# A change to a kernel

A Trainium2 kernel in raw Bass. Each change is traced through the code before it is run; then its result is given, and at the end why.

## The inputs

From the reference program:

~~~python
kernel_name = 'mk_metaformer_d1_conv_nchw512_r4_29a44b'
_drawn_inputs = setup_inputs
def setup_inputs(seed: int=0):
    np.random.seed(seed)
    _w = jnp.asarray
    def _rec_inputs():
        import jax
        import jax.numpy as jnp
        _gk = jax.random.key(seed)
        x = -0.0003482 + 1 * jax.random.normal(jax.random.fold_in(_gk, 1), (4, 128, 24, 24), jnp.float32)
        return x
    x = _rec_inputs()
    def _L0_conv_setup():
        import jax, jax.numpy as jnp
        import numpy as np
        HEADS = 8
        DIM = 128
        SCALE = (DIM // HEADS) ** (-0.5)
        key = jax.random.key(seed)
        k1, k2, k3, k4 = jax.random.split(key, 4)
        B, C, H, W = (4, DIM, 24, 24)
        x = jax.random.normal(k1, (B, C, H, W), dtype=jnp.float32)
        w_qkv = jax.random.normal(k2, (3 * DIM, DIM), dtype=jnp.float32) * DIM ** (-0.5)
        w_out = jax.random.normal(k3, (DIM, DIM), dtype=jnp.float32) * DIM ** (-0.5)
        b_out = jax.random.normal(k4, (DIM,), dtype=jnp.float32) * 0.01
        return {'x': x, 'w_qkv': w_qkv, 'w_out': w_out, 'b_out': b_out}
    _L0_conv_all = _L0_conv_setup()
    _L0_conv_in = {k: v for k, v in _L0_conv_all.items() if k in ('w_qkv', 'w_out', 'b_out')}
    del _L0_conv_all
    def _L0_ffn_setup():
        import jax, jax.numpy as jnp
        import numpy as np
        K = 2
        key = jax.random.key(seed)
        k1, k2, k3, k4 = jax.random.split(key, 4)
        B, L, D, H, E = (8, 256, 128, 256, 16)
        x = jax.random.normal(k1, (B, L, D), dtype=jnp.float32)
        W_gate = jax.random.normal(k2, (D, E), dtype=jnp.float32) * 0.02
        W1 = jax.random.normal(k3, (E, D, H), dtype=jnp.float32) * 0.02
        W2 = jax.random.normal(k4, (E, H, D), dtype=jnp.float32) * 0.02
        return {'x': x, 'W_gate': W_gate, 'W1': W1, 'W2': W2}
    _L0_ffn_all = _L0_ffn_setup()
    _L0_ffn_in = {k: v for k, v in _L0_ffn_all.items() if k in ('W_gate', 'W1', 'W2')}
    del _L0_ffn_all
    return {'x': x, 'L0_conv_w_qkv': _L0_conv_in['w_qkv'], 'L0_conv_w_out': _L0_conv_in['w_out'], 'L0_conv_b_out': _L0_conv_in['b_out'], 'L0_ffn_W_gate': _L0_ffn_in['W_gate'], 'L0_ffn_W1': _L0_ffn_in['W1'], 'L0_ffn_W2': _L0_ffn_in['W2']}
def setup_inputs(seed=0):
    import zlib
    import numpy as np
    out = dict(_drawn_inputs(seed))
    spreads = {}
    factors = {'L0_conv_b_out': 5.786, 'L0_ffn_W_gate': 8.0, 'L0_ffn_W1': 8.0, 'L0_ffn_W2': 8.0}
    for name, (base, spread) in spreads.items():
        noise = np.random.default_rng([zlib.crc32(name.encode()), seed]).standard_normal(out[name].shape)
        drawn = base * np.exp(spread * noise) if base else spread * noise
        out[name] = jnp.asarray(drawn.astype(out[name].dtype))
    for name, factor in factors.items():
        out[name] = (out[name] * factor).astype(out[name].dtype)
    return out
~~~

## The kernel

This version passes the check below. Parts that the changes do not touch are left out, as marked.

~~~python
from contextlib import ExitStack
import numpy as np
import concourse.bass as bass
from concourse import mybir
F32 = mybir.dt.float32
BF16 = mybir.dt.bfloat16
I32 = mybir.dt.int32
U32 = mybir.dt.uint32
ALU = mybir.AluOpType
ACT = mybir.ActivationFunctionType
AX = mybir.AxisListType
P = 128
B, C, H, W = 4, 128, 24, 24
HEADS = 8
HD = C // HEADS
SCALE = HD ** -0.5
E = 16
HID = 256
NHALF = HID // P
EPS_C = 1e-6
EPS_T = 1e-5
TOK = B * H * W
RG = 4
WP = 32
GT = RG * W
NG = 3
CT = NG * GT
CR = NG * RG
NCH = TOK // CT
HF = 2
HQ = HEADS // HF
NP = HEADS // 2
TOPK = 2
TS = 128
CAP = TOK + TS
RW = C + 4
ID, GATE = C, C + 1
NT = (TOPK * TOK + E * (TS - 1)) // TS + 1
AHEAD = 4
NTAB = NT + AHEAD
YROWS = TOPK * TOK
SKIP = 8192
def build(nc, x, w_qkv, w_out, b_out, w_gate, w1, w2, out):
    x_v = x.rearrange("b c h w -> c b (h w)")
    out_v = out.rearrange("b c h w -> c b (h w)")
    slots = nc.dram_tensor("slots", (E * CAP, RW), F32, kind="Internal").ap()
    y_rows = nc.dram_tensor("y_rows", (YROWS, C), F32, kind="Internal").ap()
    ctx = ExitStack()
    with ctx:
        def sb(name, shape, dt=F32):
            return ctx.enter_context(nc.sbuf_tensor(name, shape, dt))
        def sem(name):
            return ctx.enter_context(nc.semaphore(name))
# ... lines 54 to 58 left out
        bo = sb("bo", [P, 1])
        wg = sb("wg", [P, E])
        wgc = sb("wgc", [P, E])
        w1_sb = sb("w1_sb", [P, E * HID])
        w2_sb = sb("w2_sb", [P, E * NHALF * C])
        ident = sb("ident", [P, P])
        cmat = sb("cmat", [P, P])
        avg = sb("avg", [P, P])
# ... lines 67 to 73 left out
        ebase = sb("ebase", [P, E])
        ids = sb("ids", [GT, TOPK, NG])
        chunk_step = sb("chunk_step", [GT, TOPK, NG])
        carrier = sb("carrier", [1, 1])
        zero_c = sb("zero_c", [P, 1])
        eps_c = sb("eps_c", [P, 1])
        eps_t = sb("eps_t", [P, 1])
# ... lines 81 to 120 left out
        destf = sb("destf", [GT, TOPK * NG])
        dest = [sb(f"dest{i}", [GT, TOPK * NG], U32) for i in range(2)]
        rg = sb("rg", [GT, NG])
        iota_t = sb("iota_t", [P, NTAB])
        iota_p = sb("iota_p", [P, 1])
        cnt = sb("cnt", [P, E])
        nt_i = sb("nt_i", [P, E], I32)
        nt_f = sb("nt_f", [P, E])
        ct_f = sb("ct_f", [P, E])
        one_e = sb("one_e", [P, E])
        past = sb("past", [P, NTAB, E + 1])
        tw = sb("tw", [P, NTAB, E])
        first = sb("first", [P, NTAB])
        c_t = sb("c_t", [P, NTAB])
        e_t = sb("e_t", [P, NTAB])
        j128 = sb("j128", [P, NTAB])
        start = sb("start", [P, NTAB])
        skip = sb("skip", [P, NTAB])
        e_c = sb("e_c", [P, NTAB])
        rowoff = sb("rowoff", [P, NTAB], I32)
        woff = sb("woff", [P, NTAB], I32)
        xs = [sb(f"xs{i}", [P, RW]) for i in range(AHEAD)]
        xT = [sb(f"xT{i}", [P, TS]) for i in range(2)]
        h_sb = [sb(f"h_sb{i}", [P, HID]) for i in range(2)]
        hT = [sb(f"hT{i}", [P, HID]) for i in range(2)]
        y_sb = [sb(f"y_sb{i}", [P, C]) for i in range(AHEAD)]
        ret = [sb(f"ret{i}", [P, 1], U32) for i in range(AHEAD)]
        NY = TOK // P
        FB = 4
        YB = [(m, min(m + FB, NY)) for m in range(0, NY, FB)]
# ... lines 151 to 153 left out
        ps = ctx.enter_context(nc.psum_tensor("ps", [P, 8 * 512], F32))
        def bank(i, n=512, p=P):
            return ps[0:p, i * 512:i * 512 + n]
        XC_K, VAR_Q, S0, AV0, V_B, PJ_B, TR_B, RT_B = 0, 1, 2, 4, 4, 5, 6, 7
        LG = ps[0:GT, RT_B * 512:RT_B * 512 + NG * E]
        POS = ps[0:GT, RT_B * 512 + 64:RT_B * 512 + 64 + NG * E]
        CNT = ps[0:P, RT_B * 512 + 128:RT_B * 512 + 128 + E]
# ... lines 161 to 164 left out
        s_cst = sem("s_cst")
        s_cstv = sem("s_cstv")
        s_free = sem("s_free")
        s_carrier = sem("s_carrier")
        s_masks = sem("s_masks")
        s_xin = [sem(f"s_xin{i}") for i in range(2)]
        s_win = sem("s_win")
        s_w1 = sem("s_w1")
        s_w2 = sem("s_w2")
        s_pre = sem("s_pre")
        s_wtp = sem("s_wtp")
        s_wt = sem("s_wt")
# ... lines 177 to 180 left out
        s_xn = sem("s_xn")
        s_qp = sem("s_qp")
        s_kp = sem("s_kp")
        s_q = sem("s_q")
# ... lines 185 to 188 left out
        s_sub = sem("s_sub")
# ... lines 190 to 193 left out
        s_o = sem("s_o")
        s_pj = sem("s_pj")
        s_t = sem("s_t")
# ... lines 197 to 205 left out
        s_pb = sem("s_pb")
        s_macc = sem("s_macc")
        s_meta = sem("s_meta")
        s_scat = [sem(f"s_scat{i}") for i in range(2)]
        s_cnt = sem("s_cnt")
        s_tab = sem("s_tab")
        s_ld = [sem(f"s_ld{i}") for i in range(AHEAD)]
        s_trx = sem("s_trx")
        s_xT = sem("s_xT")
        s_h = sem("s_h")
        s_g = sem("s_g")
        s_th = sem("s_th")
        s_hT = sem("s_hT")
        s_yp = sem("s_yp")
        s_y = sem("s_y")
        s_ret = sem("s_ret")
        s_ysc = [sem(f"s_ysc{i}") for i in range(AHEAD)]
        s_yk = [sem(f"s_yk{i}") for i in range(len(YB))]
        s_ys = sem("s_ys")
        s_yt = sem("s_yt")
# ... lines 226 to 231 left out
        NCST = 12
        CREDIT = 1
        TPI = 2
        FPI = AHEAD
        block = ctx.enter_context(nc.Block())
        @block.sync
        def _(sp):
            sp.dma_start(wqkv_sb[:, :, :], w_qkv.rearrange("(a o) c -> o a c", a=3)).then_inc(s_win, 16)
            sp.dma_start(x_sb[:, 0:TOK // B], x_v[:, 0, :]).then_inc(s_xin[0], 16)
            sp.dma_start(wout_sb[:, :], w_out).then_inc(s_win, 16)
            sp.dma_start(bo[:, :], b_out.rearrange("(c a) -> c a", a=1)).then_inc(s_win, 16)
            sp.dma_start(wg[:, :], w_gate).then_inc(s_win, 16)
            sp.dma_start(x_sb[:, TOK // B:].rearrange("c (b n) -> c b n", b=B - 1),
                         x_v[:, 1:, :]).then_inc(s_xin[1], 16)
            sp.wait_ge(s_cstv, 2)
            sp.dma_start(slots.rearrange("(e p) w -> p e w", e=E)[0:TS, :, :],
                         pad_rows[:, :].unsqueeze(1).broadcast_to([P, E, RW])).then_inc(s_pre, 16)
            sp.sem_inc(s_free, TPI)
            with sp.Fori(0, NCH // TPI) as i:
                for c in range(TPI):
                    sp.wait_ge(s_scat[c], i * (16 * TOPK * NG) + 16 * TOPK * NG)
                    sp.sem_inc(s_free, 1)
            sp.wait_ge(s_tab, 1)
            sp.wait_ge(s_pre, 16)
            sp.wait_ge(s_scat[0], 16 * TOPK * NG * NCH // 2)
            sp.wait_ge(s_scat[1], 16 * TOPK * NG * NCH // 2)
            for u in range(AHEAD):
                off = sp.value_load(rowoff[0:1, u:u + 1], min_val=0, max_val=E * CAP - TS)
                sp.dma_start(xs[u][:, :], slots[bass.DynSlice(off, TS), :]).then_inc(s_ld[u], 16)
            with sp.Fori(0, NT // FPI) as i:
                for u in range(FPI):
                    t = i * FPI + u
                    off = sp.value_load(rowoff[0:1, bass.DynSlice(t + AHEAD, 1)], min_val=0, max_val=E * CAP - TS)
                    sp.wait_ge(s_trx, t + 1 + CREDIT)
                    sp.wait_ge(s_ret, t + 1 + CREDIT)
                    sp.wait_ge(s_y, t + 1 + CREDIT)
                    sp.dma_start(xs[u][:, :], slots[bass.DynSlice(off, TS), :]).then_inc(s_ld[u], 16)
            for u in range(AHEAD):
                sp.wait_ge(s_ysc[u], 16 * (NT // FPI))
                sp.wait_ge(s_ld[u], 16 * (NT // FPI + 1))
            y_v = y_rows.rearrange("(k n p) d -> p k n d", k=TOPK, p=P)
            for b, (n0, n1) in enumerate(YB):
                for k in range(TOPK):
                    sp.dma_start(yk[:, k, n0 * C:n1 * C].rearrange("p (n d) -> p n d", d=C),
                                 y_v[:, k, n0:n1, :]).then_inc(s_yk[b], 16)
            for b in range(B):
                sp.wait_ge(s_fin, -(-(b + 1) * (TOK // B) // (FB * P)))
                sp.dma_start(out_v[:, b, :], fin[:, b * (TOK // B):(b + 1) * (TOK // B)]).then_inc(s_out, 16)
            sp.wait_ge(s_out, 16 * B)
        @block.gpsimd
        def _(pool):
            g = nc.gpsimd
            for free in (s_ids, s_carrier):
                pool.sem_inc(free, CREDIT)
            g.memset(chunk_step[:, :, :], float(CT))
            g.memset(ident[:, :], 0.0).then_inc(s_cst, 1)
            g.memset(tri[:, :], 0.0).then_inc(s_cst, 1)
            g.memset(hmask[:, :], 1.0).then_inc(s_cst, 1)
            pool.wait_ge(s_cst, 3)
            g.affine_select(out=ident[:, :], in_=ident[:, :], compare_op=ALU.not_equal, fill=1.0,
                            base=0, pattern=[[-1, P]], channel_multiplier=1).then_inc(s_cst, 1)
            g.affine_select(out=tri[:, :], in_=tri[:, :], compare_op=ALU.is_ge, fill=1.0,
                            base=0, pattern=[[-1, GT]], channel_multiplier=1).then_inc(s_cst, 1)
            g.affine_select(out=hmask[:, :], in_=hmask[:, :], compare_op=ALU.is_ge, fill=0.0,
                            base=0, pattern=[[-HD, HEADS]], channel_multiplier=1).then_inc(s_cst, 1)
            pool.wait_ge(s_cst, 6)
            g.affine_select(out=hmask[:, :], in_=hmask[:, :], compare_op=ALU.is_ge, fill=0.0,
                            base=HD - 1, pattern=[[HD, HEADS]], channel_multiplier=-1).then_inc(s_cst, 1)
            exact = dict(allow_small_or_imprecise_dtypes=True)
            g.iota(iota_e[:, :], pattern=[[1, E]], base=0, channel_multiplier=0, **exact).then_inc(s_cst, 1)
            g.iota(ebase[:, :], pattern=[[CAP, E]], base=0, channel_multiplier=0, **exact).then_inc(s_cst, 1)
            g.iota(ids[:, :, :], pattern=[[TOK, TOPK], [GT, NG]], base=0, channel_multiplier=1,
                   **exact).then_inc(s_cst, 1)
            g.iota(iota_t[:, :], pattern=[[1, NTAB]], base=0, channel_multiplier=0, **exact).then_inc(s_cst, 1)
            g.iota(iota_p[:, :], pattern=[[0, 1]], base=0, channel_multiplier=1, **exact).then_inc(s_cst, 1)
            pool.wait_ge(s_pre, 16)
            with pool.Fori(0, NCH // TPI) as i:
                for c in range(TPI):
                    n = i * TPI + c
                    pool.wait_ge(s_rows, n + 1 + CREDIT)
                    pool.wait_ge(s_meta, n + 1)
                    g.tensor_tensor(ids[:, :, :], ids[:, :, :], chunk_step[:, :, :], ALU.add).then_inc(s_ids, 1)
                    for k in range(TOPK):
                        for gr in range(NG):
                            g.indirect_dma_start(
                                out=slots[:, :],
                                out_offset=bass.IndirectOffsetOnAxis(
                                    ap=dest[c][:, k * NG + gr:k * NG + gr + 1], axis=0),
                                in_=rows[c][:, k, gr, :], in_offset=None).then_inc(s_scat[c], 16)
            with pool.Fori(0, NT // FPI) as i:
                for u in range(FPI):
                    t = i * FPI + u
                    pool.wait_ge(s_y, t + 1 + CREDIT)
                    pool.wait_ge(s_ret, t + 1 + CREDIT)
                    pool.wait_ge(s_carrier, t + CREDIT)
                    g.tensor_tensor(carrier[:, :], zero_c[0:1, :], zero_c[0:1, :], ALU.add).then_inc(s_carrier, 1)
                    g.indirect_dma_start(
                        out=y_rows[:, :],
                        out_offset=bass.IndirectOffsetOnAxis(ap=ret[u][:, 0:1], axis=0),
                        in_=y_sb[u][:, :], in_offset=None,
                        bounds_check=YROWS - 1, oob_is_err=False).then_inc(s_ysc[u], 16)
        @block.scalar
        def _(act):
            a = nc.scalar
            for free in (s_km, s_rows, s_gx):
                act.sem_inc(free, CREDIT)
            act.dma_start(w1_sb[:, :].rearrange("d (e h) -> d e h", e=E),
                          w1.rearrange("e d h -> d e h")).then_inc(s_w1, 16)
            act.dma_start(w2_sb[:, :].rearrange("p (e f d) -> p e f d", e=E, f=NHALF),
                          w2.rearrange("e (f p) d -> p e f d", f=NHALF)).then_inc(s_w2, 16)
            act.preload_act_table_set("natural_log_exp_and_others")
            act.wait_ge(s_cst, NCST)
            act.wait_ge(s_wtp, 1)
            a.activation(wT[:, :, :], bank(1).rearrange("p (a c) -> p a c", a=4), ACT.Copy).then_inc(s_wt, 1)
            act.wait_ge(s_wtp, 2)
            a.activation(wgc[:, :], bank(0, E), ACT.Copy).then_inc(s_wt, 1)
            def norm_q_k_v(n, c):
                act.wait_ge(s_km, n + CREDIT)
                act.wait_ge(s_xc, n + 1)
                a.activation(sq[c][:, :], bank(XC_K, CT), ACT.Square).then_inc(s_sq, 1)
            def channel_rstd(n):
                act.wait_ge(s_var, n + 1)
                act.wait_ge(s_xn, n + CREDIT)
                a.activation(lnv[:, :], bank(VAR_Q, CT), ACT.Ln, bias=eps_c[:, 0:1]).then_inc(s_lnv, 1)
                act.wait_ge(s_lnv, n + 1)
                a.activation(rstd[:, :], lnv[:, :], ACT.Exp, scale=-0.5).then_inc(s_rs, 1)
            def token_rstd(n):
                act.wait_ge(s_bmv, n + 1)
                a.activation(lnv2[:, :], bmv[:, :, 1], ACT.Ln, bias=eps_t[0:GT, 0:1]).then_inc(s_lnv2, 1)
                act.wait_ge(s_lnv2, n + 1)
                a.activation(rstd2[:, :], lnv2[:, :], ACT.Exp, scale=-0.5).then_inc(s_rs2, 1)
# ... lines 363 to 368 left out
            def values(n, c):
                act.wait_ge(s_vp, n + 1)
                a.activation(vs[c][:, :], bank(V_B, NG * C), ACT.Copy).then_inc(s_vs, 1)
            def exps(n, c):
                act.wait_ge(s_sub, n + 1 + CREDIT)
                a.activation(ex[c][:, :, 0:W], es[c][:, :, :], ACT.Exp).then_inc(s_e, 1)
            def first_heads(n, c):
                act.wait_ge(s_av, n + 1)
                a.activation(av0[:, :].rearrange("p (r n) -> p r n", r=RG), av_view[:, :, 0, :], ACT.Identity,
                             bias=zero_c[:, 0:1], scale=pmask[:, 0:1]).then_inc(s_av0, 1)
            def keep_t(n, c):
                act.wait_ge(s_t, n + 1 + CREDIT)
                a.activation(t_sb[:, bass.ds(n * CT, CT)], tc[c][:, :], ACT.Copy).then_inc(s_tcp, 1)
# ... lines 382 to 396 left out
            def chunk(n, c, more):
                o = 1 - c
                if more:
                    norm_q_k_v(n + 1, o)
                    channel_rstd(n + 1)
                first_heads(n, c)
                if more:
                    masked_keys(n + 1, o)
                keep_t(n, c)
                token_rstd(n)
                if more:
                    values(n + 1, o)
                normed_rows(n, c)
                if more:
                    exps(n + 1, o)
                gate_exps(n, c)
# ... lines 413 to 420 left out
                    chunk(i * TPI + c, c, True)
            for c in range(TPI):
                chunk(NCH - TPI + c, c, c + 1 < TPI)
            def take_xT(t, q):
                act.wait_ge(s_trx, t + 1 + CREDIT)
                if not isinstance(t, int) or t >= 2:
                    act.wait_ge(s_h, t - 1)
                a.activation(xT[q][:, :], bank(q, TS), ACT.Copy).then_inc(s_xT, 1)
            def gelu(t, q):
                act.wait_ge(s_h, t + 1)
                if not isinstance(t, int) or t >= 2:
                    act.wait_ge(s_th, t - 1 + CREDIT)
                a.activation(h_sb[q][:, :], bank(2 + q, HID), ACT.Gelu).then_inc(s_g, 1)
            take_xT(0, 0)
            take_xT(1, 1)
            gelu(0, 0)
            with act.Fori(0, NT // FPI) as i:
                for u in range(FPI):
                    t = i * FPI + u
                    take_xT(t + 2, u % 2)
                    act.wait_ge(s_h, t + 2)
                    act.wait_ge(s_th, t + CREDIT)
                    a.activation(h_sb[(u + 1) % 2][:, :], bank(2 + (u + 1) % 2, HID), ACT.Gelu).then_inc(s_g, 1)
        @block.vector
        def _(dve):
            v = nc.vector
            for free in (s_xn, s_q, s_o, s_sub, s_t, s_pb, s_macc, s_hT, s_y, s_ret):
                dve.sem_inc(free, CREDIT)
            v.memset(zero_c[:, :], 0.0)
            v.memset(eps_c[:, :], EPS_C)
# ... lines 451 to 460 left out
            for c in range(2):
# ... lines 462 to 464 left out
                v.memset(rows[c][:, :, :, C:], 0.0)
            dve.wait_ge(s_cst, NCST)
            for f in range(HF):
                v.tensor_scalar(hscale[:, f, :], hmask[:, f * HQ:(f + 1) * HQ], SCALE, None,
# ... lines 469 to 474 left out
            def layer_norm(n, c):
                dve.wait_ge(s_rs, n + 1)
                v.tensor_tensor(xn[c][:, :].rearrange("p (a w) -> p a w", w=WP)[:, :, 0:W],
                                bank(XC_K, CT).rearrange("p (a w) -> p a w", w=W),
                                rstd[:, :].rearrange("p (a w) -> p a w", w=W), ALU.mult).then_inc(s_xn, 1)
            def queries(n, c):
                dve.wait_ge(s_qp, n + 1)
                v.tensor_copy(qs[c][:, :].rearrange("p (a w) -> p a w", w=WP)[:, :, 0:W],
                              bank(VAR_Q, CT).rearrange("p (a w) -> p a w", w=W)).then_inc(s_q, 1)
            NS = HF * NG * HQ
# ... lines 485 to 492 left out
            def row_sum(n, c):
                dve.wait_ge(s_e, n + 1)
                v.tensor_reduce(den[:, :], ex[c][:, :, 0:W], AX.X, ALU.add).then_inc(s_den, 1)
            def normalise(n, c):
                dve.wait_ge(s_den, n + 1)
                v.reciprocal(rden[:, :], den[:, :]).then_inc(s_rden, 1)
# ... lines 499 to 505 left out
            def attn_out(n, c):
                dve.wait_ge(s_av0, n + 1)
                v.scalar_tensor_tensor(o_sb[c][:, :].rearrange("p (r n) -> p r n", r=RG), av_view[:, :, 1, :],
                                       pmask[:, 1:2], av0[:, :].rearrange("p (r n) -> p r n", r=RG),
                                       ALU.mult, ALU.add).then_inc(s_o, 1)
            def residual(n, c):
                dve.wait_ge(s_pj, n + 1)
                v.scalar_tensor_tensor(tc[c][:, :], bank(PJ_B, CT), bo[:, 0:1], x_sb[:, bass.ds(n * CT, CT)],
                                       ALU.add, ALU.add).then_inc(s_t, 1)
# ... lines 515 to 584 left out
            def chunk(n, c, more):
                o = 1 - c
                if more:
                    layer_norm(n + 1, o)
                attn_out(n, c)
                if more:
                    queries(n + 1, o)
                residual(n, c)
                token_stats(n, c)
                if more:
                    row_max(n + 1, o)
                top2(n, c)
                if more:
                    row_sum(n + 1, o)
                    normalise(n + 1, o)
                    spread(n + 1, o)
                slot_rows(n, c)
# ... lines 602 to 614 left out
            def then(ins):
                step[0] += 1
                ins.then_inc(s_v, 1)
                dve.wait_ge(s_v, step[0])
            dve.wait_ge(s_cnt, 1)
            then(v.tensor_copy(cnt[:, :], CNT))
            then(v.tensor_scalar(nt_i[:, :], cnt[:, :], float(TS - 1), None, ALU.add))
            then(v.tensor_scalar(nt_i[:, :], nt_i[:, :], TS.bit_length() - 1, None, ALU.logical_shift_right))
            then(v.tensor_copy(nt_f[:, :], nt_i[:, :]))
            then(v.tensor_tensor_scan(ct_f[:, :], one_e[:, :], nt_f[:, :], 0.0, ALU.mult, ALU.add))
            shape = [P, NTAB, E]
            then(v.tensor_tensor(past[:, :, 1:E + 1], iota_t[:, :].unsqueeze(2).broadcast_to(shape),
                                 ct_f[:, :].unsqueeze(1).broadcast_to(shape), ALU.is_ge))
            then(v.tensor_reduce(e_t[:, :], past[:, :, 1:E + 1], AX.X, ALU.add))
# ... lines 629 to 640 left out
            then(v.tensor_tensor(skip[:, :], skip[:, :], start[:, :], ALU.subtract))
            then(v.tensor_scalar(skip[:, :], skip[:, :], iota_p[:, 0:1], float(SKIP), ALU.is_gt, ALU.mult))
            then(v.tensor_scalar(e_c[:, :], e_t[:, :], float(E - 1), None, ALU.min))
            v.tensor_scalar(woff[:, :], e_c[:, :], float(HID), None, ALU.mult)
            v.scalar_tensor_tensor(rowoff[:, :], e_c[:, :], float(CAP), start[:, :], ALU.mult,
                                   ALU.add).then_inc(s_tab, 1)
            def tile(t, u, scattered):
                dve.wait_ge(s_ld[u], scattered + 16)
                if not isinstance(scattered, int):
                    dve.wait_ge(s_ysc[u], scattered)
                v.tensor_tensor(ret[u][:, :], xs[u][:, ID:ID + 1].bitcast(U32), skip[:, bass.ds(t, 1)],
                                ALU.add).then_inc(s_ret, 1)
                dve.wait_ge(s_th, t + 1 + CREDIT)
                v.tensor_copy(hT[u % 2][:, :], bank(4 + u % 2, HID)).then_inc(s_hT, 1)
                dve.wait_ge(s_yp, t + 1)
                v.tensor_scalar(y_sb[u][:, :], bank(6 + u % 2, C), xs[u][:, GATE:GATE + 1], None,
                                ALU.mult).then_inc(s_y, 1)
            for u in range(FPI):
                tile(u, u, 0)
            with dve.Fori(1, NT // FPI) as i:
                for u in range(FPI):
                    tile(i * FPI + u, u, i * 16)
            for b, (n0, n1) in enumerate(YB):
                dve.wait_ge(s_yk[b], 16 * TOPK)
                v.tensor_tensor(ysum[:, n0 * C:n1 * C], yk[:, 0, n0 * C:n1 * C], yk[:, 1, n0 * C:n1 * C],
                                ALU.add).then_inc(s_ys, 1)
            for b, (n0, n1) in enumerate(YB):
                dve.wait_ge(s_yt, b + 1)
                v.tensor_tensor(fin[:, n0 * P:n1 * P], ps[:, n0 * P:n1 * P], t_sb[:, n0 * P:n1 * P],
                                ALU.add).then_inc(s_fin, 1)
        @block.tensor
        def _(pe):
            mm = nc.tensor.matmul
            for free in (s_th, s_trx):
                pe.sem_inc(free, CREDIT)
            pe.wait_ge(s_cst, NCST)
            pe.wait_ge(s_win, 64)
            for k in range(3):
                nc.tensor.transpose(ps[:, 512 + k * C:512 + (k + 1) * C], wqkv_sb[:, k, :], ident[:, :])
            nc.tensor.transpose(ps[:, 512 + 3 * C:512 + 4 * C], wout_sb[:, :], ident[:, :]).then_inc(s_wtp, 1)
            pe.wait_ge(s_cstv, 2)
            mm(bank(0, E), cmat[:, :], wg[:, :], start=True, stop=True).then_inc(s_wtp, 1)
            pe.wait_ge(s_wt, 2)
            pe.wait_ge(s_xin[0], 16)
            def centre(n):
                pe.wait_ge(s_km, n + CREDIT)
                mm(bank(XC_K, CT), cmat[:, :], x_sb[:, bass.ds(n * CT, CT)], start=True,
                   stop=True).then_inc(s_xc, 1)
            def variance(n, c):
                pe.wait_ge(s_sq, n + 1)
                pe.wait_ge(s_q, n + CREDIT)
                mm(bank(VAR_Q, CT), avg[:, :], sq[c][:, :], start=True, stop=True).then_inc(s_var, 1)
            def project(n, c):
                pe.wait_ge(s_xn, n + 1 + CREDIT)
                xr = xn[c][:, :].rearrange("p (a w) -> p a w", w=WP)[:, :, 0:W]
                mm(bank(VAR_Q, CT), wT[:, 0, :], xr, start=True, stop=True).then_inc(s_qp, 1)
                mm(bank(XC_K, CT), wT[:, 1, :], xr, start=True, stop=True).then_inc(s_kp, 1)
            def value_rows(n, c):
# ... lines 699 to 734 left out
            def out_proj(n, c):
                pe.wait_ge(s_o, n + 1 + CREDIT)
                mm(bank(PJ_B, CT), wT[:, 3, :],
                   o_sb[c][:, :].rearrange("p (r g i) -> p g r i", r=RG, g=NG), start=True, stop=True).then_inc(s_pj, 1)
# ... lines 739 to 758 left out
            def chunk(n, c, more):
                o = 1 - c
                if more:
                    centre(n + 1)
                attend(n, c)
                if more:
                    variance(n + 1, o)
                    project(n + 1, o)
                out_proj(n, c)
                if more:
                    value_rows(n + 1, o)
                token_major(n, c)
                if more:
                    scores(n + 1, o)
                places(n)
# ... lines 774 to 782 left out
            for c in range(TPI):
                chunk(NCH - TPI + c, c, c + 1 < TPI)
            pe.wait_ge(s_macc, NCH + CREDIT)
            mm(CNT, ones[:, :], maccb[:, :], start=True, stop=True).then_inc(s_cnt, 1)
            pe.wait_ge(s_tab, 1)
            pe.wait_ge(s_w1, 16)
            pe.wait_ge(s_w2, 16)
            def rows_T(u, q):
                nc.tensor.transpose(bank(q, TS), xs[u][:, 0:C], ident[:, :]).then_inc(s_trx, 1)
            pe.wait_ge(s_ld[0], 16)
            rows_T(0, 0)
            pe.wait_ge(s_ld[1], 16)
            rows_T(1, 1)
            wo = pe.value_load(woff[0:1, 0:1], min_val=0, max_val=(E - 1) * HID)
            pe.wait_ge(s_xT, 1)
            mm(bank(2, HID), xT[0][:, :], w1_sb[:, bass.ds(wo, HID)], start=True, stop=True).then_inc(s_h, 1)
            with pe.Fori(0, NT // FPI) as i:
                for u in range(FPI):
                    t = i * FPI + u
                    q, o = u % 2, (u + 1) % 2
                    w_now = pe.value_load(woff[0:1, bass.ds(t, 1)], min_val=0, max_val=(E - 1) * HID)
                    w_next = pe.value_load(woff[0:1, bass.ds(t + 1, 1)], min_val=0, max_val=(E - 1) * HID)
                    pe.wait_ge(s_ld[(u + 2) % AHEAD], i * 16 + 16 * (1 + (u + 2) // AHEAD))
                    pe.wait_ge(s_xT, t + 1)
                    rows_T((u + 2) % AHEAD, q)
                    pe.wait_ge(s_g, t + 1)
                    pe.wait_ge(s_hT, t + CREDIT)
                    for f in range(NHALF):
                        last = nc.tensor.transpose(ps[:, (4 + q) * 512 + f * P:(4 + q) * 512 + (f + 1) * P],
                                                   h_sb[q][:, f * P:(f + 1) * P], ident[:, :])
                    last.then_inc(s_th, 1)
                    pe.wait_ge(s_xT, t + 2)
                    mm(bank(2 + o, HID), xT[o][:, :], w1_sb[:, bass.ds(w_next, HID)], start=True,
                       stop=True).then_inc(s_h, 1)
                    pe.wait_ge(s_hT, t + 1 + CREDIT)
                    pe.wait_ge(s_y, t + CREDIT)
                    for f in range(NHALF):
                        last = mm(bank(6 + q, C), hT[q][:, f * P:(f + 1) * P],
                                  w2_sb[:, bass.ds(w_now + f * C, C)], start=(f == 0), stop=(f == NHALF - 1))
                    last.then_inc(s_yp, 1)
            pe.wait_ge(s_y, NT + CREDIT)
            pe.wait_ge(s_g, NT + 1)
            pe.wait_ge(s_xT, NT + 2)
            for b, (n0, n1) in enumerate(YB):
                pe.wait_ge(s_ys, b + 1)
                for m in range(n0, n1):
                    last = nc.tensor.transpose(ps[:, m * P:(m + 1) * P], ysum[:, m * C:(m + 1) * C], ident[:, :])
                last.then_inc(s_yt, 1)
_INS = ["x", "L0_conv_w_qkv", "L0_conv_w_out", "L0_conv_b_out", "L0_ffn_W_gate", "L0_ffn_W1", "L0_ffn_W2"]
def kernel(**inputs):
# ... lines 833 to 836 left out
    for name in _INS:
        a = np.ascontiguousarray(inputs[name])
        arrays[f"in_{name}"] = a
        args.append(nc.dram_tensor(f"in_{name}", a.shape, mybir.dt.from_np(a.dtype), kind="ExternalInput").ap())
    out = nc.dram_tensor("out_x", (B, C, H, W), F32, kind="ExternalOutput").ap()
# ... lines 842 to 845 left out
~~~

## The check

Each version is built for the chip and then run in the instruction-level simulator with its race detector on. The run must end, and the outputs must be finite and agree with the reference within bounds. A version can fail by a data race, a semaphore race, a deadlock, NaN or inf, wrong values, a read of memory that it has not written, or a refusal by the build. The simulator fills memory that was never written with NaN and refuses most reads of bytes that still belong to an earlier tile.

## Change 1, to the kernel above

~~~diff
--- before.py
+++ after.py
@@ -36,9 +36,12 @@
 RW = C + 4
 ID, GATE = C, C + 1
 NT = (TOPK * TOK + E * (TS - 1)) // TS + 1
-AHEAD = 4
-NTAB = NT + AHEAD
+XB = 8
+WB = 4
+HEAD = NT % XB
+LOOPS = NT // XB - 1
 YROWS = TOPK * TOK
+IN_RANGE = "clamped where the tile table is worked out"
 SKIP = 8192
 def build(nc, x, w_qkv, w_out, b_out, w_gate, w1, w2, out):
     x_v = x.rearrange("b c h w -> c b (h w)")
@@ -59,8 +62,7 @@
         bo = sb("bo", [P, 1])
         wg = sb("wg", [P, E])
         wgc = sb("wgc", [P, E])
-        w1_sb = sb("w1_sb", [P, E * HID])
-        w2_sb = sb("w2_sb", [P, E * NHALF * C])
+        w_sb = sb("w_sb", [P, E, HID + NHALF * C])
         ident = sb("ident", [P, P])
         cmat = sb("cmat", [P, P])
         avg = sb("avg", [P, P])
@@ -74,7 +76,6 @@
         ebase = sb("ebase", [P, E])
         ids = sb("ids", [GT, TOPK, NG])
         chunk_step = sb("chunk_step", [GT, TOPK, NG])
-        carrier = sb("carrier", [1, 1])
         zero_c = sb("zero_c", [P, 1])
         eps_c = sb("eps_c", [P, 1])
         eps_t = sb("eps_t", [P, 1])
@@ -121,30 +122,31 @@
         destf = sb("destf", [GT, TOPK * NG])
         dest = [sb(f"dest{i}", [GT, TOPK * NG], U32) for i in range(2)]
         rg = sb("rg", [GT, NG])
-        iota_t = sb("iota_t", [P, NTAB])
+        iota_t = sb("iota_t", [P, NT])
         iota_p = sb("iota_p", [P, 1])
         cnt = sb("cnt", [P, E])
         nt_i = sb("nt_i", [P, E], I32)
         nt_f = sb("nt_f", [P, E])
         ct_f = sb("ct_f", [P, E])
         one_e = sb("one_e", [P, E])
-        past = sb("past", [P, NTAB, E + 1])
-        tw = sb("tw", [P, NTAB, E])
-        first = sb("first", [P, NTAB])
-        c_t = sb("c_t", [P, NTAB])
-        e_t = sb("e_t", [P, NTAB])
-        j128 = sb("j128", [P, NTAB])
-        start = sb("start", [P, NTAB])
-        skip = sb("skip", [P, NTAB])
-        e_c = sb("e_c", [P, NTAB])
-        rowoff = sb("rowoff", [P, NTAB], I32)
-        woff = sb("woff", [P, NTAB], I32)
-        xs = [sb(f"xs{i}", [P, RW]) for i in range(AHEAD)]
+        past = sb("past", [P, NT, E + 1])
+        tw = sb("tw", [P, NT, E])
+        first = sb("first", [P, NT])
+        c_t = sb("c_t", [P, NT])
+        e_t = sb("e_t", [P, NT])
+        j128 = sb("j128", [P, NT])
+        start = sb("start", [P, NT])
+        skip = sb("skip", [P, NT])
+        e_c = sb("e_c", [P, NT])
+        rowoff = sb("rowoff", [P, NT], I32)
+        woff = sb("woff", [P, NT], I32)
+        we = [sb(f"we{i}", [P, HID + NHALF * C]) for i in range(WB)]
+        xs = [sb(f"xs{i}", [P, RW]) for i in range(XB)]
         xT = [sb(f"xT{i}", [P, TS]) for i in range(2)]
-        h_sb = [sb(f"h_sb{i}", [P, HID]) for i in range(2)]
-        hT = [sb(f"hT{i}", [P, HID]) for i in range(2)]
-        y_sb = [sb(f"y_sb{i}", [P, C]) for i in range(AHEAD)]
-        ret = [sb(f"ret{i}", [P, 1], U32) for i in range(AHEAD)]
+        hT = [sb(f"hT{i}", [P, NHALF, TS]) for i in range(2)]
+        y_sb = [sb(f"y_sb{i}", [P, C]) for i in range(XB)]
+        ret = [sb(f"ret{i}", [P, 1], U32) for i in range(XB)]
+        gate = [sb(f"gate{i}", [P, 1]) for i in range(XB)]
         NY = TOK // P
         FB = 4
         YB = [(m, min(m + FB, NY)) for m in range(0, NY, FB)]
@@ -169,8 +171,7 @@
         s_masks = sem("s_masks")
         s_xin = [sem(f"s_xin{i}") for i in range(2)]
         s_win = sem("s_win")
-        s_w1 = sem("s_w1")
-        s_w2 = sem("s_w2")
+        s_wl = sem("s_wl")
         s_pre = sem("s_pre")
         s_wtp = sem("s_wtp")
         s_wt = sem("s_wt")
@@ -209,17 +210,16 @@
         s_scat = [sem(f"s_scat{i}") for i in range(2)]
         s_cnt = sem("s_cnt")
         s_tab = sem("s_tab")
-        s_ld = [sem(f"s_ld{i}") for i in range(AHEAD)]
+        s_ld = [sem(f"s_ld{i}") for i in range(XB)]
         s_trx = sem("s_trx")
         s_xT = sem("s_xT")
         s_h = sem("s_h")
         s_g = sem("s_g")
-        s_th = sem("s_th")
-        s_hT = sem("s_hT")
+        s_we = sem("s_we")
         s_yp = sem("s_yp")
         s_y = sem("s_y")
         s_ret = sem("s_ret")
-        s_ysc = [sem(f"s_ysc{i}") for i in range(AHEAD)]
+        s_ysc = [sem(f"s_ysc{i}") for i in range(XB)]
         s_yk = [sem(f"s_yk{i}") for i in range(len(YB))]
         s_ys = sem("s_ys")
         s_yt = sem("s_yt")
@@ -232,7 +232,16 @@
         NCST = 12
         CREDIT = 1
         TPI = 2
-        FPI = AHEAD
+        def tiles(eng, step, last=NT):
+            for j in range(HEAD):
+                step(0, j)
+            with eng.Fori(0, LOOPS) as i:
+                for j in range(HEAD, HEAD + XB):
+                    step(i, j)
+            for t in range(HEAD + LOOPS * XB, last):
+                step(0, t)
+        def used(i, j):
+            return i * 16 + 16 * (j // XB + 1)
         block = ctx.enter_context(nc.Block())
         @block.sync
         def _(sp):
@@ -255,20 +264,28 @@
             sp.wait_ge(s_pre, 16)
             sp.wait_ge(s_scat[0], 16 * TOPK * NG * NCH // 2)
             sp.wait_ge(s_scat[1], 16 * TOPK * NG * NCH // 2)
-            for u in range(AHEAD):
-                off = sp.value_load(rowoff[0:1, u:u + 1], min_val=0, max_val=E * CAP - TS)
-                sp.dma_start(xs[u][:, :], slots[bass.DynSlice(off, TS), :]).then_inc(s_ld[u], 16)
-            with sp.Fori(0, NT // FPI) as i:
-                for u in range(FPI):
-                    t = i * FPI + u
-                    off = sp.value_load(rowoff[0:1, bass.DynSlice(t + AHEAD, 1)], min_val=0, max_val=E * CAP - TS)
-                    sp.wait_ge(s_trx, t + 1 + CREDIT)
-                    sp.wait_ge(s_ret, t + 1 + CREDIT)
-                    sp.wait_ge(s_y, t + 1 + CREDIT)
-                    sp.dma_start(xs[u][:, :], slots[bass.DynSlice(off, TS), :]).then_inc(s_ld[u], 16)
-            for u in range(AHEAD):
-                sp.wait_ge(s_ysc[u], 16 * (NT // FPI))
-                sp.wait_ge(s_ld[u], 16 * (NT // FPI + 1))
+            def load(off, i, j):
+                sp.dma_start(xs[j % XB][:, :], slots[bass.DynSlice(off, TS), :]).then_inc(s_ld[j % XB], 16)
+            def offsets(t, n):
+                return nc.values_load_multi_w_load_instructions(
+                    rowoff[0:1, bass.ds(t, n)], engines=(sp.engine,), min_val=0, max_val=E * CAP - TS,
+                    skip_runtime_bounds_check_because=IN_RANGE)[1]
+            for j0 in range(0, XB, 4):
+                for j, off in enumerate(offsets(j0, 4)):
+                    load(off, 0, j0 + j)
+            def reload(i, j, off):
+                t = i * XB + j
+                sp.wait_ge(s_trx, t + 1)
+                sp.wait_ge(s_ret, t + 1)
+                load(off, i, j)
+            for j, off in enumerate(offsets(XB, HEAD)):
+                reload(0, j, off)
+            with sp.Fori(0, LOOPS) as i:
+                for j0 in range(HEAD, HEAD + XB, 4):
+                    for j, off in enumerate(offsets(i * XB + j0 + XB, 4)):
+                        reload(i, j0 + j, off)
+            for b in range(XB):
+                sp.wait_ge(s_ysc[b], 16 * len(range(b, NT, XB)))
             y_v = y_rows.rearrange("(k n p) d -> p k n d", k=TOPK, p=P)
             for b, (n0, n1) in enumerate(YB):
                 for k in range(TOPK):
@@ -281,7 +298,7 @@
         @block.gpsimd
         def _(pool):
             g = nc.gpsimd
-            for free in (s_ids, s_carrier):
+            for free in (s_ids,):
                 pool.sem_inc(free, CREDIT)
             g.memset(chunk_step[:, :, :], float(CT))
             g.memset(ident[:, :], 0.0).then_inc(s_cst, 1)
@@ -302,7 +319,7 @@
             g.iota(ebase[:, :], pattern=[[CAP, E]], base=0, channel_multiplier=0, **exact).then_inc(s_cst, 1)
             g.iota(ids[:, :, :], pattern=[[TOK, TOPK], [GT, NG]], base=0, channel_multiplier=1,
                    **exact).then_inc(s_cst, 1)
-            g.iota(iota_t[:, :], pattern=[[1, NTAB]], base=0, channel_multiplier=0, **exact).then_inc(s_cst, 1)
+            g.iota(iota_t[:, :], pattern=[[1, NT]], base=0, channel_multiplier=0, **exact).then_inc(s_cst, 1)
             g.iota(iota_p[:, :], pattern=[[0, 1]], base=0, channel_multiplier=1, **exact).then_inc(s_cst, 1)
             pool.wait_ge(s_pre, 16)
             with pool.Fori(0, NCH // TPI) as i:
@@ -318,27 +335,24 @@
                                 out_offset=bass.IndirectOffsetOnAxis(
                                     ap=dest[c][:, k * NG + gr:k * NG + gr + 1], axis=0),
                                 in_=rows[c][:, k, gr, :], in_offset=None).then_inc(s_scat[c], 16)
-            with pool.Fori(0, NT // FPI) as i:
-                for u in range(FPI):
-                    t = i * FPI + u
-                    pool.wait_ge(s_y, t + 1 + CREDIT)
-                    pool.wait_ge(s_ret, t + 1 + CREDIT)
-                    pool.wait_ge(s_carrier, t + CREDIT)
-                    g.tensor_tensor(carrier[:, :], zero_c[0:1, :], zero_c[0:1, :], ALU.add).then_inc(s_carrier, 1)
-                    g.indirect_dma_start(
-                        out=y_rows[:, :],
-                        out_offset=bass.IndirectOffsetOnAxis(ap=ret[u][:, 0:1], axis=0),
-                        in_=y_sb[u][:, :], in_offset=None,
-                        bounds_check=YROWS - 1, oob_is_err=False).then_inc(s_ysc[u], 16)
+            def scatter_outputs(i, j):
+                b = j % XB
+                pool.wait_ge(s_y, i * XB + j + 1)
+                pool.sem_inc(s_carrier, 1)
+                g.indirect_dma_start(
+                    out=y_rows[:, :], out_offset=bass.IndirectOffsetOnAxis(ap=ret[b][:, 0:1], axis=0),
+                    in_=y_sb[b][:, :], in_offset=None,
+                    bounds_check=YROWS - 1, oob_is_err=False).then_inc(s_ysc[b], 16)
+            tiles(pool, scatter_outputs)
         @block.scalar
         def _(act):
             a = nc.scalar
             for free in (s_km, s_rows, s_gx):
                 act.sem_inc(free, CREDIT)
-            act.dma_start(w1_sb[:, :].rearrange("d (e h) -> d e h", e=E),
-                          w1.rearrange("e d h -> d e h")).then_inc(s_w1, 16)
-            act.dma_start(w2_sb[:, :].rearrange("p (e f d) -> p e f d", e=E, f=NHALF),
-                          w2.rearrange("e (f p) d -> p e f d", f=NHALF)).then_inc(s_w2, 16)
+            act.dma_start(w_sb[:, :, 0:HID], w1.rearrange("e d h -> d e h")).then_inc(s_wl, 16)
+            for f in range(NHALF):
+                act.dma_start(w_sb[:, :, HID + f * C:HID + (f + 1) * C],
+                              w2[:, f * P:(f + 1) * P, :].rearrange("e p d -> p e d")).then_inc(s_wl, 16)
             act.preload_act_table_set("natural_log_exp_and_others")
             act.wait_ge(s_cst, NCST)
             act.wait_ge(s_wtp, 1)
@@ -421,30 +435,27 @@
                     chunk(i * TPI + c, c, True)
             for c in range(TPI):
                 chunk(NCH - TPI + c, c, c + 1 < TPI)
-            def take_xT(t, q):
-                act.wait_ge(s_trx, t + 1 + CREDIT)
-                if not isinstance(t, int) or t >= 2:
-                    act.wait_ge(s_h, t - 1)
-                a.activation(xT[q][:, :], bank(q, TS), ACT.Copy).then_inc(s_xT, 1)
-            def gelu(t, q):
-                act.wait_ge(s_h, t + 1)
-                if not isinstance(t, int) or t >= 2:
-                    act.wait_ge(s_th, t - 1 + CREDIT)
-                a.activation(h_sb[q][:, :], bank(2 + q, HID), ACT.Gelu).then_inc(s_g, 1)
+            def take_xT(i, j):
+                act.wait_ge(s_trx, i * XB + j + 1)
+                a.activation(xT[j % 2][:, :], bank(j % 2, TS), ACT.Copy).then_inc(s_xT, 1)
+            def gelu(i, j):
+                act.wait_ge(s_h, i * XB + j + 1)
+                a.activation(hT[j % 2][:, :, :].rearrange("p f s -> p (f s)"), bank(2 + j % 2, HID),
+                             ACT.Gelu).then_inc(s_g, 1)
+            def tile(i, j):
+                last = isinstance(i, int)
+                if not last or j + 2 < NT:
+                    take_xT(i, j + 2)
+                if not last or j + 1 < NT:
+                    gelu(i, j + 1)
             take_xT(0, 0)
-            take_xT(1, 1)
+            take_xT(0, 1)
             gelu(0, 0)
-            with act.Fori(0, NT // FPI) as i:
-                for u in range(FPI):
-                    t = i * FPI + u
-                    take_xT(t + 2, u % 2)
-                    act.wait_ge(s_h, t + 2)
-                    act.wait_ge(s_th, t + CREDIT)
-                    a.activation(h_sb[(u + 1) % 2][:, :], bank(2 + (u + 1) % 2, HID), ACT.Gelu).then_inc(s_g, 1)
+            tiles(act, tile)
         @block.vector
         def _(dve):
             v = nc.vector
-            for free in (s_xn, s_q, s_o, s_sub, s_t, s_pb, s_macc, s_hT, s_y, s_ret):
+            for free in (s_xn, s_q, s_o, s_sub, s_t, s_pb, s_macc):
                 dve.sem_inc(free, CREDIT)
             v.memset(zero_c[:, :], 0.0)
             v.memset(eps_c[:, :], EPS_C)
@@ -622,7 +633,7 @@
             then(v.tensor_scalar(nt_i[:, :], nt_i[:, :], TS.bit_length() - 1, None, ALU.logical_shift_right))
             then(v.tensor_copy(nt_f[:, :], nt_i[:, :]))
             then(v.tensor_tensor_scan(ct_f[:, :], one_e[:, :], nt_f[:, :], 0.0, ALU.mult, ALU.add))
-            shape = [P, NTAB, E]
+            shape = [P, NT, E]
             then(v.tensor_tensor(past[:, :, 1:E + 1], iota_t[:, :].unsqueeze(2).broadcast_to(shape),
                                  ct_f[:, :].unsqueeze(1).broadcast_to(shape), ALU.is_ge))
             then(v.tensor_reduce(e_t[:, :], past[:, :, 1:E + 1], AX.X, ALU.add))
@@ -641,25 +652,48 @@
             then(v.tensor_tensor(skip[:, :], skip[:, :], start[:, :], ALU.subtract))
             then(v.tensor_scalar(skip[:, :], skip[:, :], iota_p[:, 0:1], float(SKIP), ALU.is_gt, ALU.mult))
             then(v.tensor_scalar(e_c[:, :], e_t[:, :], float(E - 1), None, ALU.min))
-            v.tensor_scalar(woff[:, :], e_c[:, :], float(HID), None, ALU.mult)
+            v.tensor_scalar(woff[:, :], e_c[:, :], float(HID + NHALF * C), None, ALU.mult)
             v.scalar_tensor_tensor(rowoff[:, :], e_c[:, :], float(CAP), start[:, :], ALU.mult,
                                    ALU.add).then_inc(s_tab, 1)
-            def tile(t, u, scattered):
-                dve.wait_ge(s_ld[u], scattered + 16)
-                if not isinstance(scattered, int):
-                    dve.wait_ge(s_ysc[u], scattered)
-                v.tensor_tensor(ret[u][:, :], xs[u][:, ID:ID + 1].bitcast(U32), skip[:, bass.ds(t, 1)],
+            dve.wait_ge(s_tab, 1)
+            def ahead(off, i, j):
+                b = j % XB
+                dve.wait_ge(s_ld[b], used(i, j))
+                if j >= XB:
+                    dve.wait_ge(s_ysc[b], used(i, j - XB))
+                elif not isinstance(i, int):
+                    dve.wait_ge(s_ysc[b], i * 16)
+                v.tensor_copy(gate[b][:, :], xs[b][:, GATE:GATE + 1])
+                v.tensor_tensor(ret[b][:, :], xs[b][:, ID:ID + 1].bitcast(U32), skip[:, bass.ds(i * XB + j, 1)],
                                 ALU.add).then_inc(s_ret, 1)
-                dve.wait_ge(s_th, t + 1 + CREDIT)
-                v.tensor_copy(hT[u % 2][:, :], bank(4 + u % 2, HID)).then_inc(s_hT, 1)
-                dve.wait_ge(s_yp, t + 1)
-                v.tensor_scalar(y_sb[u][:, :], bank(6 + u % 2, C), xs[u][:, GATE:GATE + 1], None,
+                v.tensor_copy(we[j % WB][:, :], w_flat[:, bass.ds(off, HID + NHALF * C)]).then_inc(s_we, 1)
+            def expert_offsets(t, n):
+                return nc.values_load_multi_w_load_instructions(
+                    woff[0:1, bass.ds(t, n)], engines=(dve.engine,), min_val=0,
+                    max_val=(E - 1) * (HID + NHALF * C), skip_runtime_bounds_check_because=IN_RANGE)[1]
+            def tile(i, j, off):
+                b = j % XB
+                if off is not None:
+                    ahead(off, i, j + 2)
+                dve.wait_ge(s_yp, i * XB + j + 1)
+                v.tensor_scalar(y_sb[b][:, :], bank(6 + j % 2, C), gate[b][:, :], None,
                                 ALU.mult).then_inc(s_y, 1)
-            for u in range(FPI):
-                tile(u, u, 0)
-            with dve.Fori(1, NT // FPI) as i:
-                for u in range(FPI):
-                    tile(i * FPI + u, u, i * 16)
+            dve.wait_ge(s_wl, 16 * (1 + NHALF))
+            w_flat = w_sb[:, :, :].rearrange("p e n -> p (e n)")
+            offs = expert_offsets(0, HEAD + 2)
+            ahead(offs[0], 0, 0)
+            ahead(offs[1], 0, 1)
+            for j in range(HEAD):
+                tile(0, j, offs[j + 2])
+            with dve.Fori(0, LOOPS) as i:
+                for j0 in range(HEAD, HEAD + XB, 4):
+                    for j, off in enumerate(expert_offsets(i * XB + j0 + 2, 4)):
+                        tile(i, j0 + j, off)
+            t0 = HEAD + LOOPS * XB
+            for j0 in range(t0, NT, 4):
+                offs = expert_offsets(j0 + 2, min(4, NT - j0 - 2))
+                for j in range(4):
+                    tile(0, j0 + j, offs[j] if j < len(offs) else None)
             for b, (n0, n1) in enumerate(YB):
                 dve.wait_ge(s_yk[b], 16 * TOPK)
                 v.tensor_tensor(ysum[:, n0 * C:n1 * C], yk[:, 0, n0 * C:n1 * C], yk[:, 1, n0 * C:n1 * C],
@@ -671,8 +705,6 @@
         @block.tensor
         def _(pe):
             mm = nc.tensor.matmul
-            for free in (s_th, s_trx):
-                pe.sem_inc(free, CREDIT)
             pe.wait_ge(s_cst, NCST)
             pe.wait_ge(s_win, 64)
             for k in range(3):
@@ -784,45 +816,34 @@
                 chunk(NCH - TPI + c, c, c + 1 < TPI)
             pe.wait_ge(s_macc, NCH + CREDIT)
             mm(CNT, ones[:, :], maccb[:, :], start=True, stop=True).then_inc(s_cnt, 1)
-            pe.wait_ge(s_tab, 1)
-            pe.wait_ge(s_w1, 16)
-            pe.wait_ge(s_w2, 16)
-            def rows_T(u, q):
-                nc.tensor.transpose(bank(q, TS), xs[u][:, 0:C], ident[:, :]).then_inc(s_trx, 1)
-            pe.wait_ge(s_ld[0], 16)
+            def rows_T(i, j):
+                pe.wait_ge(s_ld[j % XB], used(i, j))
+                nc.tensor.transpose(bank(j % 2, TS), xs[j % XB][:, 0:C], ident[:, :]).then_inc(s_trx, 1)
+            def hidden(i, j):
+                pe.wait_ge(s_we, i * XB + j + 1)
+                pe.wait_ge(s_xT, i * XB + j + 1)
+                for f in range(NHALF):
+                    last = mm(ps[:, (2 + j % 2) * 512 + f * TS:(2 + j % 2) * 512 + (f + 1) * TS],
+                              we[j % WB][:, f * P:(f + 1) * P], xT[j % 2][:, :], start=True, stop=True)
+                last.then_inc(s_h, 1)
+            def outputs(i, j):
+                pe.wait_ge(s_g, i * XB + j + 1)
+                for f in range(NHALF):
+                    last = mm(bank(6 + j % 2, C), hT[j % 2][:, f, :],
+                              we[j % WB][:, HID + f * C:HID + (f + 1) * C], start=(f == 0), stop=(f == NHALF - 1))
+                last.then_inc(s_yp, 1)
+            def tile(i, j):
+                last = isinstance(i, int)
+                if not last or j + 2 < NT:
+                    rows_T(i, j + 2)
+                if not last or j + 1 < NT:
+                    hidden(i, j + 1)
+                outputs(i, j)
             rows_T(0, 0)
-            pe.wait_ge(s_ld[1], 16)
-            rows_T(1, 1)
-            wo = pe.value_load(woff[0:1, 0:1], min_val=0, max_val=(E - 1) * HID)
-            pe.wait_ge(s_xT, 1)
-            mm(bank(2, HID), xT[0][:, :], w1_sb[:, bass.ds(wo, HID)], start=True, stop=True).then_inc(s_h, 1)
-            with pe.Fori(0, NT // FPI) as i:
-                for u in range(FPI):
-                    t = i * FPI + u
-                    q, o = u % 2, (u + 1) % 2
-                    w_now = pe.value_load(woff[0:1, bass.ds(t, 1)], min_val=0, max_val=(E - 1) * HID)
-                    w_next = pe.value_load(woff[0:1, bass.ds(t + 1, 1)], min_val=0, max_val=(E - 1) * HID)
-                    pe.wait_ge(s_ld[(u + 2) % AHEAD], i * 16 + 16 * (1 + (u + 2) // AHEAD))
-                    pe.wait_ge(s_xT, t + 1)
-                    rows_T((u + 2) % AHEAD, q)
-                    pe.wait_ge(s_g, t + 1)
-                    pe.wait_ge(s_hT, t + CREDIT)
-                    for f in range(NHALF):
-                        last = nc.tensor.transpose(ps[:, (4 + q) * 512 + f * P:(4 + q) * 512 + (f + 1) * P],
-                                                   h_sb[q][:, f * P:(f + 1) * P], ident[:, :])
-                    last.then_inc(s_th, 1)
-                    pe.wait_ge(s_xT, t + 2)
-                    mm(bank(2 + o, HID), xT[o][:, :], w1_sb[:, bass.ds(w_next, HID)], start=True,
-                       stop=True).then_inc(s_h, 1)
-                    pe.wait_ge(s_hT, t + 1 + CREDIT)
-                    pe.wait_ge(s_y, t + CREDIT)
-                    for f in range(NHALF):
-                        last = mm(bank(6 + q, C), hT[q][:, f * P:(f + 1) * P],
-                                  w2_sb[:, bass.ds(w_now + f * C, C)], start=(f == 0), stop=(f == NHALF - 1))
-                    last.then_inc(s_yp, 1)
-            pe.wait_ge(s_y, NT + CREDIT)
-            pe.wait_ge(s_g, NT + 1)
-            pe.wait_ge(s_xT, NT + 2)
+            rows_T(0, 1)
+            hidden(0, 0)
+            tiles(pe, tile)
+            pe.wait_ge(s_y, NT)
             for b, (n0, n1) in enumerate(YB):
                 pe.wait_ge(s_ys, b + 1)
                 for m in range(n0, n1):
~~~

### Trace

1. The hunks, in order.
 - Constants: `AHEAD`, `NTAB` go; `XB = 8`, `WB = 4`, `HEAD`, `LOOPS` arrive.
 - Weights: `w1_sb`, `w2_sb` become `w_sb` [P, 16, 512]; `carrier` goes.
 - Tables shrink to NT columns; `we` x4, `gate` x8, 8-deep `xs`, `y_sb`, `ret` arrive; `h_sb` goes, `hT` is written by ACT.
 - Semaphores: `s_w1`, `s_w2` become `s_wl`; `s_th`, `s_hT` go; `s_we` arrives; `s_ld`, `s_ysc` become eight each.
 - `tiles` and `used` are helpers.
 - SP: prefetch of eight and `reload`, without its `s_y` wait.
 - Pool: scatter waits only on `s_y`.
 - ACT: three weight DMAs; `gelu` reads banks 2/3 and writes `hT`.
 - DVE: credits dropped; `ahead` and `tile`; y from banks 6/7.
 - PE: `rows_T` on banks 0/1, `hidden` on 2/3, `outputs` on 6/7; the `s_y` and `s_hT` waits are gone from the tile loop.

2. Trip counts. NT = (4608 + 2032)//128 + 1 = 51 + 1 = 52. HEAD = 4, LOOPS = 5. `tiles` covers 0..3, then i = 0..4 with j = 4..11 giving 4..43, then 44..51. All 52 tiles occur once. XB is even and a multiple of WB, so `j % 2`, `j % WB` and `j % XB` all equal the residues of t.

3. SP. The prefetch loads 0..7. `offsets(XB, HEAD)` gives 8..11 and `reload` puts them in xs[0..3]. The loop's last group is 4*8 + 8 + 8 = 48..51, so no table column past 51 is read. `reload` of t waits `s_trx >= t+1` (transpose read done) and `s_ret >= t+1`; the `gate` copy stands before the `ret` operation in DVE's FIFO, so the incrementing operation is the later xs reader. Can y still read xs after the refill? No: y takes its factor from `gate[b]`, so dropping `s_y` here is sound.

4. Load counts. For t = 43+8 = 51, i = 0, j = 51: `used` = 16*7 = 112 on s_ld[3], whose loads are 3, 11, ..., 51, seven in all. For a middle tile i = 2, j = 9 (t = 25): 32 + 32 = 64, the fourth load of slot 1. Each next load of a slot is issued after PE and DVE have both consumed the earlier one, so increments of two DMAs cannot fill one count.

5. Weight arithmetic. `woff` is e*512, at most 7680; 7680 + 512 = 8192 is the width of `w_flat`. `s_wl` is waited at 48, the total of three DMAs. w2 block f is at column 256 + f*128 of each expert, where `outputs` reads. `hidden` forms [hidden, token] with w1 as stationary, `gelu` keeps that, and `outputs` contracts hidden rows to [token, C]. The values agree with the old path.

6. DVE tables. `dve.wait_ge(s_tab, 1)` precedes the register loads of `woff`. Head: offsets 0..5, `ahead` 0..5. Loop: `ahead` for j+2, tiles 6..45. Tail: `expert_offsets(46, 4)`, then `expert_offsets(50, 2)`; tiles 50 and 51 get None. In the loop at i = 0, j = 6 or 7, `s_ysc[b]` is waited at 0, which asks for nothing on a slot's first use.

7. `ret[b]` and `y_sb[b]` against the scatter eight tiles earlier. For T = 50, `used(0, 42)` = 16*6 = 96; slot 2's scatters before T are 2, 10, 18, 26, 34, 42, six. Closed by `dve.wait_ge(s_ysc[b], used(i, j - XB))`. The Pool scatter needs both `ret` and `y_sb`; y(t) follows `ret(t)`, with PE's wait on `s_we` and DVE's on `s_yp` between them, so `s_y` carries both. The `carrier` write had no consumer.

8. `gate[b]` as a pointer scalar on its own engine: the Trainium skill says an immediate same-engine read can be stale without a semaphore. Here `gate(T)` precedes the `s_we` increment, PE's `hidden(T)` waits on it, and y(T) waits `s_yp >= T+1`. The round trip orders it.

9. `we[j % WB]`: `ahead(T)` overwrites T-4's copy. DVE's tile(T-3) has already waited `s_yp >= T-2`, so `outputs(T-3)` and everything before it on PE is complete. Sound through T = 51.

10. Banks 0/1 and `xT`. `rows_T(T)` is in PE tile(T-2); `hidden(T-2)` earlier waited `s_xT >= T-1`, so ACT has read the bank. For T = 2, `hidden(0, 0)` waited `s_xT >= 1`. `take_xT(T)` waits on transpose T, behind `hidden(T-2)`; PE matmuls complete in program order by the Trainium skill's TensorE page. `rows_T(0)` lost its own `s_tab` wait, yet its load was issued after SP's `s_tab` wait.

11. Banks 2/3 and `hT`. `hidden(T)` follows `outputs(T-2)`, which waited `s_g >= T-1`, so the bank's reader is done. `gelu(T)` waits for `hidden(T)`, queued behind `outputs(T-2)`, so `hT[T%2]` is free. Two `start=True` products in one bank use disjoint columns and neither accumulates afterwards.

12. Banks 6/7. `outputs(T)` writes `bank(6 + j % 2, C)`, last read by DVE's y(T-2). The old `pe.wait_ge(s_y, t + CREDIT)` is gone, leaving `pe.wait_ge(s_g, i * XB + j + 1)`. What carries y(T-2) to PE? Within DVE's tile(T-2) the order is `ahead(T)`, wait `s_yp`, y(T-2). So `s_we >= T+1`, waited by `hidden(T)`, proves only y(T-3). PE tile(T), however, runs `hidden(T+1)` before `outputs(T)`, and its `s_we >= T+2` comes from `ahead(T+1)` in DVE tile(T-1), after y(T-2). Trial T = 20: `hidden(21)` waits `s_we >= 22`, from DVE tile(19), which stands after y(18). Ordered.

13. The last trips. T = 50: `hidden(51)` waits `s_we >= 52`, from `ahead(51)` in DVE tile(49), after y(48). Bank 6 is safe. T = 51: `if not last or j + 1 < NT` is false for j = 51, since 52 < 52 fails, so there is no `hidden(52)` and no further `s_we` wait. `outputs(51)` writes bank 7, whose reader is y(49). DVE tile(49) issued `ahead(51)`, which raised `s_we` to 52, before y(49).

14. Can another path carry y(49)? `s_g >= 52` comes from `gelu(51)`, which waits `s_h >= 52` from `hidden(51)`, whose waits are `s_we >= 52` and `s_xT >= 52`. ACT waits only on `s_trx` and `s_h`. The final transpose's `s_ld[3]` comes from a reload tied to tile 43. `pe.wait_ge(s_y, NT)` stands after `outputs(51)`. None includes the increment `s_y` = 50. Program order of two different engines supplies nothing. The read by y(49) and the write by `outputs(51)` touch the same 128 columns of bank 7, unordered. The work between them makes an overlap in time unlikely, but it is not a wait.

15. Weighing. Slots, offsets, prefetch depth and values close. The zero-valued register wait in step 6 is a small residual doubt. The fault met first is the end-of-loop one: the ordering of banks 6/7 is borrowed from the next tile's `hidden`, and the last tile has none. A race detector that follows semaphore order should report PE's write of bank 7 in tile 51 against VectorE's read for tile 49. The forecast is a data race.

Verdict before the run: it fails with a data race (chance of passing: 14 in 100).

### Result

The version failed with a data race.

~~~text
PsumBankConflict: PSUM bank conflict (core 0): PE WRITE(ps) and the earlier DVE READ(ps) both use PSUM bank 7, partitions 0-31, and nothing orders them: the earlier instruction is DVE instruction #573 and engine PE is only synchronized with DVE instructions through #572.
Prior Instruction I-1557 : DVE TensorScalarPtr wait:S[s_yp]>=50 out=[dt.float32@y_sb1_set:[[128, 128], [1, 128]]] in=[dt.float32@ps_set+3584:[[4096, 128], [1, 128]], dt.float32@gate1_set:[[1, 128], [1, 1]]] op0=AluOpType.mult reverse0=False op1=AluOpType.bypass reverse1=False apply_transpose=False is_tensor_scalar_addr=False is_scalar_tensor_tensor=False is_tensor_tensor_scan=False negate_second_output=False  update:S[s_y]++1
Current Instruction I-2293 :  PE Matmult wait:S[s_g]>=52 out=[dt.float32@ps_set+3584:[[4096, 128], [1, 128]]] in=[dt.float32@we3_set+256:[[512, 128], [1, 128]], dt.float32@hT1_set:[[256, 128], [1, 128]]] start_tensor_calc=True stop_tensor_calc=False tile_size=(128, 128) tile_position=(0, 0) 
~~~

## Trying a fix

Steps 12 to 14 found this: #573, waiting `s_yp>=50`, is y(49); I-2293, waiting `s_g>=52`, is `outputs(51)`, both on bank 7. Tile 51 has no next `hidden`, so PE itself must wait for `s_y` at 50, NT - 2, there alone.

~~~diff
--- before.py
+++ after.py
@@ -839,4 +839,6 @@
                 if not last or j + 1 < NT:
                     hidden(i, j + 1)
+                else:
+                    pe.wait_ge(s_y, NT - 2)
                 outputs(i, j)
             rows_T(0, 0)
~~~

The `else` branch is met only at tile 51, where `s_y` at 50 proves y(49) before bank 7 is rewritten. y(49) needs `outputs(49)`, already issued, so no cycle arises. Increments of `s_y` come from one engine in order. Later transposes reuse banks 0 to 4 after PE's waits on `s_g` and `s_xT` at 52. A fault in the unreached final stage is the remaining risk, judged small. Chance of passing: 92 in 100.

The patched version passed the check.

The run confirms that the wait for 50 orders tile 51's write behind y(49), and that the stages after it pass the check; the patched version was not run on a chip. The patch cures the fault and keeps the change, giving up only `outputs(51)` starting before y(49) has ended. "PE itself must wait" is too strong: `gelu(51)` could wait for `s_y` at 50 before its `s_g` increment.

## Why change 1 failed

Here PE may rewrite a PSUM bank only after VectorE's last read of it has finished, and a wait, direct or through a chain of other waits, must carry that order. Before the change, `pe.wait_ge(s_y, t + CREDIT)` did so directly for each tile. Afterwards the order was borrowed from the next tile's `hidden`, which the last tile skips.

The missing order is real on a chip: the Trainium skill's PSUM page says hardware neither arbitrates nor stalls, and an overlap raises `PSUM_COLLISION` and gives mostly wrong read data. Whether the two overlap in time was not run; that the intervening hidden layer, gelu and matmuls make it unlikely is an estimate.

The trace in hindsight. The forecast of the trace was right. Steps 12 to 14 hold and decided it: the indirect order through `s_we`, its absence at tile 51, and the search for another path.

The patched version's pass shows, for the simulator, no further fault in slots, offsets, `gate`, `we` or the zero-valued wait in step 6.

To carry over. When a software-pipelined loop drops a wait that guards the reuse of a buffer, here a PSUM bank, and relies on a wait made for the next tile, check the last tile, where the next tile's work is skipped: name the wait, or the chain of waits, that covers the buffer's previous reader there.
